# A change to a kernel

A Trainium2 kernel in raw Bass. Each change is traced through the code before it is run; then its result is given, and at the end why.

## The inputs

From the reference program:

~~~python
kernel_name = 'mk_sandwich_d2_jaxref_r8_c09c84'
~~~

The reference program's inputs, by name, type and shape:

~~~text
L0_attn_x: float32 [16, 512, 128]
L0_attn_w_qkv: float32 [3072, 128]
L0_attn_w_out: float32 [128, 1024]
L0_ffn_centroids: float32 [8, 128]
L0_ffn_ln_g: float32 [128]
L0_ffn_ln_b: float32 [128]
L0_ffn_w1: float32 [8, 128, 512]
L0_ffn_b1: float32 [8, 512]
L0_ffn_w2: float32 [8, 512, 128]
L0_ffn_b2: float32 [8, 128]
L1_attn_Wqkv: float32 [128, 384]
L1_attn_bqkv: float32 [384]
L1_attn_Wout: float32 [128, 128]
L1_attn_bout: float32 [128]
L1_ffn_W1: float32 [128, 512]
L1_ffn_b1: float32 [512]
L1_ffn_quantum_phases: float32 [512]
L1_ffn_quantum_weights_real: float32 [512]
L1_ffn_quantum_weights_imag: float32 [512]
L1_ffn_W2: float32 [512, 128]
L1_ffn_b2: float32 [128]
~~~

## The kernel

This version passes the check below. Parts that the changes do not touch are left out, as marked.

~~~python
from collections import namedtuple
from contextlib import ExitStack
import numpy as np
import concourse.bass as bass
from concourse import mybir
F32 = mybir.dt.float32
F32R = mybir.dt.float32r
BF16 = mybir.dt.bfloat16
I32 = mybir.dt.int32
ALU = mybir.AluOpType
ACT = mybir.ActivationFunctionType
AX_X = mybir.AxisListType.X
# ... lines 13 to 16 left out
def l0_attention(nc, x_in, w_l0, wo_l0, rope_l0, masks_q, masks_k, ident_in, x1, mean, comb1):
    NB, T, C = x_in.shape
# ... lines 19 to 25 left out
    QD = 32
# ... lines 27 to 29 left out
    SCALE = HD ** -0.5
    x_v = x_in.rearrange("b (t p) c -> b p t c", p=128)
    with ExitStack() as ctx:
        def sb(name, shape, dt=F32):
            return ctx.enter_context(nc.sbuf_tensor("a_" + name, shape, dt))
        def ps(name, shape):
            return ctx.enter_context(nc.psum_tensor("a_" + name, shape, F32))
        def sem(name):
            return ctx.enter_context(nc.semaphore("a_" + name))
# ... lines 39 to 46 left out
        ones = sb("ones", [128, QD])
# ... lines 48 to 78 left out
        proj = [ps(f"proj{k}", [128, HALF]) for k in range(2)]
        s_ps = [ps(f"s{k}", [128, HALF]) for k in range(2)]
        t_ps = [ps(f"t{k}", [128, HALF]) for k in range(2)]
        o_ps = ps("o", [128, HALF])
        y_ps = ps("y", [128, HALF])
# ... lines 84 to 155 left out
        def program(engine, step):
# ... lines 157 to 159 left out
            with engine.Fori(1, NB // 2 - 1) as i:
# ... lines 161 to 201 left out
        def _(pool):
            nc.gpsimd.memset(neg_half[:], -0.5).then_inc(const_set, 1)
            nc.gpsimd.memset(ones[:], 1.0).then_inc(const_set, 1)
# ... lines 205 to 239 left out
        def _(act):
# ... lines 241 to 274 left out
            def exponentials(m, sm):
                if sm % 2 == 0 and not (isinstance(m, int) and m < 4):
                    act.wait_ge(av_done, m - 2)
                for h in range(2):
# ... lines 279 to 281 left out
                    for c in range(2):
                        rows = slice(64 * c, 64 * c + 64)
                        nc.scalar.activation(dst[rows, :, 64 * c:64 * c + HB], src[rows], ACT.Exp,
                                             scale=SCALE).then_inc(exp_done, 1)
# ... lines 286 to 308 left out
        def _(dve):
# ... lines 310 to 321 left out
            def normalised(b):
                dve.wait_ge(comb_ready, b + 1)
                for t in range(NT):
                    ins = nc.vector.tensor_scalar(xpre[:, t, :], xpre[:, t, :], mv1[:, t, 0:1], comb[:, t:t + 1],
                                                  ALU.subtract, ALU.mult)
                ins.then_inc(xn_ready, 1)
            def turned_low(b, k):
                dve.wait_ge(xnT_hi_ready, b + 1)
                nc.vector.tensor_tensor(xnT_lo[k][:], turn[:], xnT_hi[k][:], ALU.subtract).then_inc(xnT_ready, 1)
# ... lines 331 to 334 left out
            nc.vector.tensor_tensor(w_lo[:], w_whole, w_hi[:], ALU.subtract).then_inc(w_ready, 1)
# ... lines 336 to 348 left out
            def output(b):
                dve.wait_ge(rstd2_ready, b + 1)
                for t in range(NT):
                    ins = nc.vector.tensor_scalar(ysb[:, t, :], ysb[:, t, :], mv2[:, t, 0:1],
                                                  rstd2[:, t:t + 1], ALU.subtract, ALU.mult)
# ... lines 354 to 422 left out
        def _(pe):
# ... lines 424 to 443 left out
            def rows(quad, chunk):
                for t in range(NT):
                    for half in range(2):
                        ins = nc.tensor.matmul(y_ps[:, t * 128:(t + 1) * 128],
                                               oT[:, 2 * (chunk % 2) + half, t * 128:(t + 1) * 128],
                                               wo_sb[:, 2 * chunk + half, :], start=(chunk, t, half) == (0, 0, 0),
                                               stop=True, skip_group_check=True)
# ... lines 451 to 469 left out
            def mask(bank, table):
                for c in range(2):
                    for h in range(2):
                        rows = slice(HD * h, HD * h + HD)
                        nc.tensor.matmul(bank[h][64 * c:64 * c + 64, 0:NT * HB], identb[rows, HD * h:HD * h + HD],
                                         table[rows, c, :], start=True, stop=True, skip_group_check=True)
# ... lines 476 to 483 left out
            def max_scores(s):
                mask(s_ps, mq)
                for t in range(NT):
                    for c in range(2):
                        at = 128 * t + 64 * c
                        for h in range(2):
                            rows = slice(HD * h, HD * h + HD)
                            ins = nc.tensor.matmul(s_ps[h][64 * c:64 * c + 64, HB * t:HB * (t + 1)],
                                                   qB[s % 2][rows, at:at + 64], kB[s % 2][rows, at:at + HB],
                                                   start=False, stop=True, skip_group_check=True)
                            if t == NT - 1 and c == 1:
                                ins.then_inc(s_done, 1)
            def shifted_scores(s):
                mask(t_ps, mk)
                for t in range(NT):
                    for c in range(2):
                        at = 128 * t + 64 * c
                        width = min(HB, T - at)
                        for h in range(2):
                            rows = slice(HD * h, HD * h + HD)
                            nc.tensor.matmul(t_ps[h][64 * c:64 * c + 64, HB * t:HB * t + width],
                                             kT[s % 4][rows, at:at + 64], qT[s % 4][rows, at:at + width],
                                             start=False, stop=True, skip_group_check=True)
            def shifts(m, s):
                pe.wait_ge(max_done, 2 * m + 2)
                for h in range(2):
                    for t in range(NT):
                        def shift(c, first, width, tile, frm):
                            return nc.tensor.matmul(t_ps[h][64 * c:64 * c + 64, first:first + width],
                                                    nmax[s % 2][:, h, tile:tile + 1].to_broadcast([128, 64]),
                                                    identb[:, frm:frm + width], start=False, stop=True,
                                                    skip_group_check=True)
# ... lines 516 to 520 left out
            def sums(k_p):
                for t in range(NT):
                    for i in range(4):
                        ins = nc.tensor.matmul(o_ps[QD * i:QD * (i + 1), 128 * t:128 * t + widths[t]], ones[:],
                                               pT[k_p][i][:, BAND * t:BAND * t + widths[t]], start=t == 0,
                                               stop=t == NT - 1, skip_group_check=True)
                ins.then_inc(den_done, 1)
            def weighted_values(chunk, k_v, k_p, half):
                for t in range(NT):
                    for i in range(4):
                        col = (4 * chunk + i) * HD + QD * half
                        ins = nc.tensor.matmul(o_ps[QD * i:QD * (i + 1), 128 * t:128 * t + widths[t]],
                                               v_sb[k_v][:, t, col:col + QD],
                                               pT[k_p][i][:, BAND * t:BAND * t + widths[t]], start=t == 0,
                                               stop=t == NT - 1, skip_group_check=True)
# ... lines 536 to 551 left out
                    pe.wait_ge(norm_done, 2 * quad + 2)
                    if chunk == 0 and before >= LAG_ROWS + PAIRS:
                        pe.wait_ge(y_copied, batch_of(b, s, LAG_ROWS))
                    rows(quad, chunk)
                if s % 2 == 1 and alive(LAG_REST, before, left):
                    quad, chunk = quad_of(b, s, LAG_REST)
                    pe.wait_ge(norm_done, 2 * quad + 1)
                    weighted_values(chunk, k if s >= LAG_REST else 1 - k, chunk % 2, 1)
                if formed("v", s, left):
                    bv, kv, nv = v_unit(b, k, s)
                    bank = bank_of(b, k, s, "v", before, left)
                    if s == V_FIRST:
                        pe.wait_ge(xnT_ready, bv + 1)
                    value(kv, nv, bank, scores_next)
                else:
                    scores_next()
                if maxima:
                    max_scores((s - LAG_MAX) % PAIRS)
                if shifted:
                    shifted_scores((s - LAG_EXP) % PAIRS)
                    shifts(n - LAG_EXP, (s - LAG_EXP) % PAIRS)
                if s % 2 == 1 and alive(LAG_SUM, before, left):
                    quad, chunk = quad_of(b, s, LAG_SUM)
                    pe.wait_ge(exp_done, 8 * quad + 8)
                    if before >= LAG_SUM + 2:
                        pe.wait_ge(norm_done, 2 * quad)
                    sums(chunk % 2)
                if s % 2 == 0 and alive(LAG_HEAD, before, left):
                    quad, chunk = quad_of(b, s, LAG_HEAD)
                    pe.wait_ge(rden_done, quad + 1)
                    if chunk == 0:
                        use, _, _ = use_of(b if s >= LAG_HEAD else b - 1, k, V_FIRST - 1, "v", left + s - V_FIRST + 1)
                        pe.wait_ge(copied, use + 1)
                    weighted_values(chunk, k if s >= LAG_HEAD else 1 - k, chunk % 2, 0)
            program(pe, step)
def routing(nc, x1, pos, mean, comb, cent_t, ln_g, ln_b, ident_in, ones_in, before_in, sorted_x):
    _, TILES, C = x1.shape
    E = cent_t.shape[1]
    CAP = TILES * 128 // E
    G4 = 4
    DIGITS = 8
    TIES = 3
    with ExitStack() as ctx:
        def sb(name, shape, dt=F32):
            return ctx.enter_context(nc.sbuf_tensor("b_" + name, shape, dt))
        def ps(name, shape):
            return ctx.enter_context(nc.psum_tensor("b_" + name, shape, F32))
        def sem(name):
            return ctx.enter_context(nc.semaphore("b_" + name))
        cent = sb("cent", [128, E])
        gamma = sb("gamma", [128, 1])
        beta = sb("beta", [128, 1])
        ident = sb("ident", [128, 128])
        ones = sb("ones", [128, 128], BF16)
        before = sb("before", [128, 128], BF16)
        zz = [sb(f"zz{k}", [128, G4, C]) for k in range(2)]
        nT = [sb(f"nT{k}", [128, G4 * 128]) for k in range(2)]
        score = sb("score", [128, E, TILES])
        sign = sb("sign", [128, E, TILES], I32)
        key = sb("key", [128, E, TILES], I32)
        half_i = sb("half_i", [128, E, TILES], I32)
        half_j = sb("half_j", [128, E, TILES], I32)
        hi1 = sb("hi1", [128, E, TILES])
        lo1 = sb("lo1", [128, E, TILES])
        free = sb("free", [128, TILES])
        place = sb("place", [128, TILES])
        a1 = sb("a1", [128, TILES])
        b1 = sb("b1", [128, TILES])
        eq = sb("eq", [128, TILES])
        above = sb("above", [128, TILES])
        above2 = sb("above2", [128, TILES])
        tied = sb("tied", [128, TILES], BF16)
        taken = sb("taken", [128, TILES], BF16)
        run = sb("run", [128, TILES])
        rank = sb("rank", [128, TILES])
        junk = sb("junk", [128, TIES, TILES])
        junk3 = sb("junk3", [128, TIES])
        steps = sb("steps", [128, DIGITS, TIES])
        first = sb("first", [128, TIES])
        base = sb("base", [128, 1])
# ... lines 632 to 644 stand in the diff
        zz_ready = sem("zz_ready")
        zz_turned = sem("zz_turned")
        nT_ready = sem("nT_ready")
        sc_done = sem("sc_done")
# ... lines 649 to 654 stand in the diff
        pos_ready = sem("pos_ready")
# ... lines 656 to 661 stand in the diff
                one(m, m % 2)
            with engine.Fori(2, GROUPS // 2) as i:
                for k in range(2):
                    one(2 * i + k, k)
        def at_least(m, n):
            return not isinstance(m, int) or m >= n
        block = ctx.enter_context(nc.Block())
        @block.sync
        def _(sp):
            sp.dma_start(cent[:], cent_t).then_inc(loaded, 16)
            sp.dma_start(gamma[:], ln_g).then_inc(loaded, 16)
            sp.dma_start(beta[:], ln_b).then_inc(loaded, 16)
            sp.dma_start(ident[:], ident_in).then_inc(loaded, 16)
            sp.dma_start(ones[:], ones_in).then_inc(loaded, 16)
            sp.dma_start(before[:], before_in).then_inc(loaded, 16)
        @block.gpsimd
        def _(pool):
            pool.wait_ge(pos_ready, 1)
            for t in range(TILES):
                pool.indirect_dma_start(out=sorted_x, out_offset=bass.IndirectOffsetOnAxis(ap=pos[:, t:t + 1], axis=0),
                                        in_=x1[:, t, :], in_offset=None).then_inc(scattered, 16)
            pool.wait_ge(scattered, 16 * TILES)
        @block.scalar
        def _(act):
            act.wait_ge(loaded, 16 * NLOADS)
            def one(m, k):
                act.wait_ge(zz_turned, m + 1)
                if at_least(m, 2):
# ... lines 690 to 695 stand in the diff
            def scores(m, k):
                pe.wait_ge(nT_ready, m + 1)
                if at_least(m, 2):
                    pe.wait_ge(sc_kept, m - 1)
                for t in range(G4):
                    ins = nc.tensor.matmul(sp_ps[k][:, t * E:(t + 1) * E], nT[k][:, t * 128:(t + 1) * 128], cent[:],
                                           start=True, stop=True)
                ins.then_inc(sc_done, 1)
            def one(m, k):
                pe.wait_ge(zz_ready, m + 1)
                if at_least(m, 2):
                    pe.wait_ge(nT_ready, m - 1)
                for t in range(G4):
                    ins = nc.tensor.transpose(tp[k][:, t * 128:(t + 1) * 128], zz[k][:, t, :], ident[:])
                ins.then_inc(zz_turned, 1)
                if at_least(m, 1):
# ... lines 712 to 725 stand in the diff
        @block.vector
        def _(dve):
            chained = [0]
            def link(ins):
                chained[0] += 1
                ins.then_inc(chain, 1)
                dve.wait_ge(chain, chained[0])
            link(nc.vector.memset(base[:], 0.0))
            nc.vector.memset(free[:], 1.0)
            nc.vector.memset(place[:], 0.0)
# ... lines 736 to 746 stand in the diff
                                      sp_ps[k][:, 0:G4 * E].rearrange("p (t e) -> p e t", e=E)).then_inc(sc_kept, 1)
            def one(m, k):
                if at_least(m, 2):
                    dve.wait_ge(zz_turned, m - 1)
                for u in range(G4):
                    t = m * G4 + u
                    ins = nc.vector.tensor_scalar(zz[k][:, u, :], x1[:, t, :], mean[:, bass.ds(t, 1)],
                                                  comb[:, bass.ds(t, 1)], ALU.subtract, ALU.mult)
                ins.then_inc(zz_ready, 1)
                if at_least(m, 2):
                    kept(m - 2, k)
            groups(dve, one)
            for m in range(GROUPS - 2, GROUPS):
                kept(m, m % 2)
            dve.wait_ge(sc_kept, GROUPS)
            bits = score[:].bitcast(I32)
            link(nc.vector.tensor_scalar(sign[:], bits, 31, -2 ** 31, ALU.arith_shift_right, ALU.bitwise_or))
            link(nc.vector.tensor_tensor(key[:], bits, sign[:], ALU.bitwise_xor))
            nc.vector.tensor_scalar(half_i[:], key[:], 16, 0xffff, ALU.arith_shift_right, ALU.bitwise_and)
# ... lines 766 to 772 stand in the diff
                    step[0] += 1
                    ins.then_inc(chain, 1)
                    dve.wait_ge(chain, PER * e + done + step[0])
                totals = [0]
# ... lines 777 to 796 stand in the diff
                                                                 float(4 ** d), tries_base[:], ALU.mult, ALU.add)
                            step[0] += 2
                            ins.then_inc(chain, 1)
                            nc.vector.scalar_tensor_tensor(thr[:], digit[:], float(4 ** d), thr[:],
                                                           ALU.mult, ALU.add).then_inc(chain, 1)
                            dve.wait_ge(chain, PER * e + done + step[0] - 1)
                        else:
                            link(nc.vector.scalar_tensor_tensor(thr[:], digit[:], 1.0, thr[:], ALU.mult, ALU.add))
                def ranked(flags_done, n):
                    flags_done.then_inc(tied_ready, 1)
                    dve.wait_ge(rank_ready, n)
                    link(nc.vector.tensor_tensor_scan(run[:], one_col[:], all_ps[:, 0:TILES], 0.0, ALU.mult, ALU.add))
                    link(nc.vector.tensor_tensor(run[:], run[:], all_ps[:, 0:TILES], ALU.subtract))
                    link(nc.vector.tensor_tensor(rank[:], run[:], pre_ps[:, 0:TILES], ALU.add))
                if last:
                    ins = nc.vector.tensor_copy(taken[:], free[:])
                    ranked(ins, 2 * e + 1)
# ... lines 814 to 828 stand in the diff
                    link(nc.vector.tensor_tensor(above[:], above[:], above2[:], ALU.add))
                    link(nc.vector.tensor_tensor(eq[:], eq[:], above[:], ALU.add))
                    ins = nc.vector.tensor_copy(taken[:], eq[:])
                    ranked(ins, 2 * e + 2)
                link(nc.vector.scalar_tensor_tensor(run[:], rank[:], base[:], taken[:], ALU.add, ALU.mult))
                nc.vector.tensor_tensor(place[:], place[:], run[:], ALU.add)
# ... lines 835 to 841 stand in the diff
            nc.vector.tensor_copy(pos[:], place[:]).then_inc(pos_ready, 1)
def expert_ffn(nc, sorted_x, w1_d, b1_d, w2_d, b2_d, ln_g, ln_b, ident_in, sorted_out):
    N, C = sorted_x.shape
    E, _, F = w1_d.shape
    CH = 512
    NT = CH // 128
    NF = F // 128
    U = 4
    TURNS = N // CH // U
    assert N // E == 2 * CH
    x_v = sorted_x.rearrange("(n p t) c -> n p t c", p=128, t=NT)
    o_v = sorted_out.rearrange("(n p t) c -> n p t c", p=128, t=NT)
    with ExitStack() as ctx:
        def sb(name, shape, dt=F32):
            return ctx.enter_context(nc.sbuf_tensor("c_" + name + "_", shape, dt))
        def ps(name, shape):
            return ctx.enter_context(nc.psum_tensor("c_" + name + "_", shape, F32))
        def sem(name):
            return ctx.enter_context(nc.semaphore("c_" + name))
        gamma = sb("gamma", [128, 1])
        beta = sb("beta", [128, 1])
        ident = sb("ident", [128, 128])
        w1 = [sb(f"w1_{k}", [128, F]) for k in range(2)]
        w2 = [sb(f"w2_{k}", [128, NF, C]) for k in range(2)]
        b1 = [sb(f"b1_{k}", [128, NF]) for k in range(2)]
        b2 = [sb(f"b2_{k}", [128, 1]) for k in range(2)]
        xs = [sb(f"xs_{k}", [128, NT, C]) for k in range(U)]
        mv = [sb(f"mv_{k}", [128, NT, 2]) for k in range(U)]
        st = [sb(f"st_{k}", [128, NT, 6]) for k in range(2)]
        rstd = [sb(f"rstd_{k}", [128, NT]) for k in range(U)]
        comb = [sb(f"comb_{k}", [128, NT]) for k in range(U)]
        va = sb("va", [128, NT])
        vb = sb("vb", [128, NT])
        neg_half = sb("neg_half", [128, NT])
        zz = [sb(f"zz_{k}", [128, NT, C]) for k in range(2)]
        z = [sb(f"z_{k}", [128, NT, C]) for k in range(U)]
        hT = [sb(f"hT_{k}", [128, CH]) for k in range(2)]
        gT = [sb(f"gT_{k}", [128, NF, CH]) for k in range(2)]
        yT = sb("yT", [128, CH])
        res = sb("res", [128, NT, C])
        resn = sb("resn", [128, NT, C])
        st2 = sb("st2", [128, NT, 6])
        mv2 = sb("mv2", [128, NT, 2])
        ve2 = sb("ve2", [128, NT])
        rstd2 = sb("rstd2", [128, NT])
        mark = sb("mark", [128, 1])
        in_ps = [ps(f"in_{k}", [128, CH]) for k in range(2)]
        h_ps = [ps(f"h_{k}", [128, CH]) for k in range(2)]
        y_ps = [ps(f"y_{k}", [128, CH]) for k in range(2)]
        back_ps = [ps(f"back_{k}", [128, CH]) for k in range(2)]
        loaded = sem("loaded")
        w_in = [sem(f"w_in{k}") for k in range(2)]
        xs_in = [sem(f"xs_in{k}") for k in range(U)]
        const_set = sem("const_set")
        stat_step = sem("stat_step")
        stats = sem("stats")
        rstd_ready = sem("rstd_ready")
        comb_ready = sem("comb_ready")
        zz_ready = sem("zz_ready")
        turned = sem("turned")
        hT_ready = sem("hT_ready")
        h_done = sem("h_done")
        gelu_done = sem("gelu_done")
        y_done = sem("y_done")
        yT_ready = sem("yT_ready")
        back_done = sem("back_done")
        post_step = sem("post_step")
        var2_ready = sem("var2_ready")
        rstd2_ready = sem("rstd2_ready")
        x2_ready = sem("x2_ready")
        stored = sem("stored")
        def chunks(engine, one):
            for u in range(U):
                one(0, u, u == 0, False)
            with engine.Fori(1, TURNS - 1) as i:
                for u in range(U):
                    one(i, u, False, False)
            for u in range(U):
                one(TURNS - 1, u, False, True)
        block = ctx.enter_context(nc.Block())
        @block.sync
        def _(sp):
            def weights(e, k):
                sp.dma_start(w1[k][:], w1_d[e]).then_inc(w_in[k], 16)
                sp.dma_start(w2[k][:], w2_d[e].rearrange("(f p) c -> p f c", p=128)).then_inc(w_in[k], 16)
                sp.dma_start(b1[k][:], b1_d[e]).then_inc(w_in[k], 16)
# ... lines 928 to 948 left out
            with sp.Fori(0, TURNS - 1) as i:
# ... lines 950 to 953 left out
        def _(pool):
# ... lines 955 to 965 left out
            def one(i, u, first, last):
                c = U * i + u
                if not first:
# ... lines 969 to 974 left out
        def _(act):
            def turn_in(c, k):
                act.wait_ge(turned, c + 1)
                nc.scalar.activation(hT[k % 2][:], in_ps[k % 2][:], ACT.Identity, bias=beta[:],
                                     scale=gamma[:]).then_inc(hT_ready, 1)
            act.wait_ge(loaded, 16 * 3)
            turn_in(0, 0)
            def second(c, u):
                act.wait_ge(y_done, c + 1)
                nc.scalar.activation(yT[:], y_ps[u % 2][:], ACT.Identity, bias=b2[u // 2][:]).then_inc(yT_ready, 1)
            def one(i, u, first, last):
# ... lines 986 to 989 left out
                for f in range(NF):
                    act.wait_ge(h_done, NF * c + f + 1)
                    nc.scalar.activation(gT[u % 2][:, f, :], h_ps[f % 2][:], ACT.Gelu_apprx_tanh,
                                         bias=b1[w][:, f:f + 1]).then_inc(gelu_done, 1)
                    if f == 1 and not first:
# ... lines 995 to 1000 left out
        def _(dve):
# ... lines 1002 to 1017 left out
            def normalised(c, k):
                dve.wait_ge(comb_ready, c + 1)
                for t in range(NT):
                    last = nc.vector.tensor_scalar(zz[k % 2][:, t, :], xs[k][:, t, :], mv[k][:, t, 0:1],
                                                   comb[k][:, t:t + 1], ALU.subtract, ALU.mult)
                last.then_inc(zz_ready, 1)
            def plain(c, k):
                dve.wait_ge(rstd_ready, c + 1)
                for t in range(NT):
                    nc.vector.tensor_scalar(z[k][:, t, :], xs[k][:, t, :], mv[k][:, t, 0:1],
                                            rstd[k][:, t:t + 1], ALU.subtract, ALU.mult)
# ... lines 1029 to 1033 left out
            def link(c, k, ins):
                ins.then_inc(post_step, 1)
                dve.wait_ge(post_step, 5 * c + k)
# ... lines 1037 to 1048 left out
            def output(c, u):
                dve.wait_ge(rstd2_ready, c + 1)
                for t in range(NT):
                    ins = nc.vector.tensor_scalar(resn[:, t, :], res[:, t, :], mv2[:, t, 0:1], rstd2[:, t:t + 1],
                                                  ALU.subtract, ALU.mult)
# ... lines 1054 to 1056 left out
            def one(i, u, first, last):
                c = U * i + u
                if not first:
# ... lines 1060 to 1062 left out
                if not first:
# ... lines 1064 to 1073 left out
        def _(pe):
# ... lines 1075 to 1095 left out
            def one(i, u, first, last):
# ... lines 1097 to 1101 left out
                for f in range(NF):
                    if f >= 2 or not first:
# ... lines 1104 to 1106 left out
                    if f == 1 and not first:
                        second(c - 1, (u - 1) % U)
                    if f == 2 and not first:
# ... lines 1110 to 1115 left out
def l1_attention(nc, x, pos, sorted_rows, mean, rstd, wqk_d, wv_d, bqk_d, bv_d, wo_d, bo_d, rope_d, ident_in):
    _, TILES, C = x.shape
    NT = 4
    T = NT * 128
# ... lines 1120 to 1122 left out
    HP = H // 2
# ... lines 1124 to 1149 left out
    with ExitStack() as ctx:
        def sb(name, shape, dt=F32):
            return ctx.enter_context(nc.sbuf_tensor("d_" + name + "_", shape, dt))
        def ps(name, shape):
            return ctx.enter_context(nc.psum_tensor("d_" + name + "_", shape, F32))
        def sem(name):
            return ctx.enter_context(nc.semaphore("d_" + name))
# ... lines 1157 to 1159 left out
        ones = sb("ones", [2 * HP, T], BF16)
# ... lines 1161 to 1168 left out
        whole = [sb(f"whole{k}", [128, T]) for k in range(2)]
# ... lines 1170 to 1199 left out
        s_ps = [ps(f"s{k}", [128, 2, T]) for k in range(2)]
        t_ps = [ps(f"t{k}", [128, T]) for k in range(3)]
        o_ps = ps("o", [128, T])
# ... lines 1203 to 1242 left out
        def turns(engine, step):
# ... lines 1244 to 1246 left out
            with engine.Fori(1, NB // 2 - 1) as i:
# ... lines 1248 to 1264 left out
        for at in range(STAT_IN, STEPS * NB + LAST + 1):
            turn, n = Turn(at // STEPS, 0, 0), at % STEPS
            e = of(turn, n, unit_at(n) - AHEAD)
            if e is not None:
                s_place[unit_at(n), e.n] = len(s_place)
                s_count[unit_at(n), e.n] = max(s_count.values(), default=0) + 2
            for what in due(FOR_DVE, n):
                e = of(turn, n, FOR_DVE[what])
                if e is not None:
                    s_place[what, e.n] = len(s_place)
                    s_count[what, e.n] = max(s_count.values(), default=0) + 1
# ... lines 1276 to 1302 left out
        def _(sp):
# ... lines 1304 to 1307 left out
            for k in range(2):
                sp.dma_start(ks[k][SHIFT:SHIFT + 65:64, :, :], ones[:]).then_inc(stack_set, 16)
# ... lines 1310 to 1337 left out
        def _(pool):
# ... lines 1339 to 1348 left out
            nc.gpsimd.memset(ones[:], 1.0).then_inc(const_set, 1)
# ... lines 1350 to 1352 left out
            def rope_product(e, c):
                pool.wait_ge(t_read, t_done_by(f"q{c}", e))
                nc.gpsimd.tensor_tensor(prod[:, c, :], prod[:, c, :], rope[:, c, :], ALU.mult).then_inc(roped, 1)
                if c % 2:
                    pool.wait_ge(roped, 4 * e.n + c + 1)
                    nc.gpsimd.tensor_tensor(whole[c // 2][:], prod[:, c - 1, :], prod[:, c, :],
# ... lines 1359 to 1370 left out
            def rests(e, side):
                pool.wait_ge(part1, 2 * e.n + side + 1)
                nc.gpsimd.tensor_tensor(rest[side][:], whole[side][:], part[side][:, 0, :],
                                        ALU.subtract).then_inc(rest_ready, 1)
            def third_parts(e, side):
                pool.wait_ge(part2, 2 * e.n + side + 1)
                nc.gpsimd.tensor_tensor(part[side][:, 2, :], rest[side][:], part[side][:, 1, :],
                                        ALU.subtract).then_inc(part3, 1)
# ... lines 1379 to 1427 left out
        def _(act):
# ... lines 1429 to 1438 left out
            def read(what, e):
                first = isinstance(e.n, int) and e.n < 1
                act.wait_ge(t_formed, t_done_by(what, e))
                bank = t_bank(what, e)
                if what == "turn_in":
                    if not first:
                        act.wait_ge(t_formed, t_done_by("v", earlier(e)))
                    nc.scalar.copy(zT[:], bank[:]).then_inc(t_read, 1)
                if what[0] == "q":
                    c = int(what[1])
                    if c % 2 == 0 and not first:
                        act.wait_ge(whole_ready, 2 * (e.n - 1) + c // 2 + 1)
                    nc.scalar.activation(prod[:, c, :], bank[:], ACT.Identity, bias=bqk[:, c:c + 1]).then_inc(t_read, 1)
                if what == "v":
                    if not first:
# ... lines 1454 to 1457 left out
                if what == "y":
                    if not first:
                        act.wait_ge(yn_ready, 2 * e.n)
                    nc.scalar.copy(yb[:].rearrange("p t c -> p (t c)"), bank[:]).then_inc(t_read, 1)
            def step(turn, n):
# ... lines 1463 to 1477 left out
                for side in range(2):
                    e = of(turn, n, FIRST_PART[side])
                    if e is not None:
# ... lines 1481 to 1483 left out
                        nc.scalar.copy(part[side][:, 0, :], whole[side][:]).then_inc(part1, 1)
# ... lines 1485 to 1490 left out
        def _(dve):
# ... lines 1492 to 1496 left out
            def aggregated(st, mv, ve, step_sem, done, n):
# ... lines 1498 to 1503 left out
                nc.vector.tensor_scalar(ve[:], mv[:, :, 1], 1e-5, None, ALU.add).then_inc(done, 1)
            def normalised(e, half):
# ... lines 1506 to 1509 left out
                for t in range(2 * half, 2 * half + 2):
                    ins = nc.vector.tensor_scalar(zz[:, t, :], x[:, NT * e.n + t, :], mv1[e.k][:, t, 0:1],
                                                  rstd1[e.k][:, t:t + 1], ALU.subtract, ALU.mult)
# ... lines 1513 to 1537 left out
            def output(e, half):
# ... lines 1539 to 1542 left out
                for t in range(2 * half, 2 * half + 2):
                    ins = nc.vector.tensor_scalar(yn[:, t, :], yb[:, t, :], mv2[:, t, 0:1], rstd2[:, t:t + 1],
                                                  ALU.subtract, ALU.mult)
# ... lines 1546 to 1616 left out
        def _(pe):
# ... lines 1618 to 1678 left out
            def weighted(e, g, kt, halves):
# ... lines 1680 to 1685 left out
                for half in halves:
                    cols = slice(half * T // 2, (half + 1) * T // 2)
                    for i in range(GH):
                        ins = nc.tensor.matmul(o_ps[HC * i:HC * (i + 1), cols], v[e.k][:, kt, g * GH + i, :],
                                               pT[kt][i // 2][:, i % 2, cols], start=(kt, half) == (0, 0),
                                               stop=(kt, half) == (NT - 1, 1), skip_group_check=True)
                if halves[-1] == 1:
                    ins.then_inc(av_done, 1)
            def step(turn, n):
# ... lines 1695 to 1721 left out
                for g in range(NG):
                    for at, kt, halves in VALUES:
                        e = of(turn, n, UNITS * g + at)
                        if e is not None:
                            weighted(e, g, kt, halves)
# ... lines 1727 to 1730 left out
def l1_ffn(nc, x, mean, rstd, w1_d, b1_d, phase_d, real_d, imag_d, w2_d, b2_d, ident_in, out):
    _, TILES, C = x.shape
# ... lines 1733 to 1735 left out
    F = w1_d.shape[1]
    NF = F // 128
    U = 2
    TURNS = NCH // U
    INV = 1.0 / (2 * np.pi)
    MAGIC = 1.5 * 2.0 ** 23
    P1 = 6.28125
    P2 = float(np.float32(int((2 * np.pi - P1) * 2 ** 21) / 2 ** 21))
    P3 = float(np.float32(2 * np.pi - P1 - P2))
# ... lines 1745 to 1747 left out
    with ExitStack() as ctx:
        def sb(name, shape, dt=F32):
            return ctx.enter_context(nc.sbuf_tensor("e_" + name + "_", shape, dt))
        def ps(name, shape):
            return ctx.enter_context(nc.psum_tensor("e_" + name + "_", shape, F32))
        def sem(name):
            return ctx.enter_context(nc.semaphore("e_" + name))
        w1 = sb("w1", [128, F])
        w2 = sb("w2", [128, NF, C])
        b1 = sb("b1", [128, NF])
# ... lines 1758 to 1767 left out
        whole = sb("whole", [128, NF])
# ... lines 1769 to 1791 left out
        in_ps = ps("in", [128, CH])
        h_ps = [ps(f"h{k}", [128, CH]) for k in range(NF)]
        y_ps = [ps(f"y{k}", [128, CH]) for k in range(U)]
        loaded = sem("loaded")
        const_set = sem("const_set")
        chain = sem("chain")
# ... lines 1798 to 1818 left out
        def chunks(engine, one):
            for c in range(2 * U):
                one(c, c // U, c % U, c, NCH - c)
            with engine.Fori(2, TURNS - 1) as i:
# ... lines 1823 to 1828 left out
        def _(sp):
            for dst, src in ((ident, ident_in), (w1, w1_d), (phase, phase_d), (b1, b1_d), (real, real_d), (imag, imag_d),
                             (b2, b2_d), (w2, w2_d.rearrange("(f p) c -> p f c", p=128))):
                sp.dma_start(dst[:], src).then_inc(loaded, 16)
            with sp.Fori(0, TURNS) as i:
# ... lines 1834 to 1866 left out
        def _(act):
            act.wait_ge(angles, 1)
            nc.scalar.activation(sine[:], theta[:], ACT.Sin, scale=TURN)
            nc.scalar.activation(cosine[:], quarter[:], ACT.Sin, scale=TURN).then_inc(sines, 1)
# ... lines 1871 to 1873 left out
            def rows(c, k):
# ... lines 1875 to 1877 left out
                for t in range(NT):
                    ins = nc.scalar.activation(yn[k][:, t, :], y_ps[k][:, t * C:(t + 1) * C], ACT.Identity,
                                               bias=shift2[k][:, t:t + 1], scale=rstd2[k][:, t:t + 1])
# ... lines 1881 to 1883 left out
            def angle(c, f):
                act.wait_ge(h_done, NF * c + f + 1)
                nc.scalar.activation(turns[f][:], h_ps[f][:], ACT.Identity, bias=offset[:, f:f + 1],
                                     scale=0.1 * INV).then_inc(turns_ready, 1)
            def sin(c, f):
                act.wait_ge(frac_ready, NF * c + f + 1)
                nc.scalar.activation(sn[f % 2][:], frac[f % 2][:], ACT.Sin, scale=TURN).then_inc(sin_ready, 1)
            def relu(c, k, f):
# ... lines 1892 to 1894 left out
                nc.scalar.activation(gT[k][:, f, :], pre[f % 2][:], ACT.Relu, bias=b1[:, f:f + 1]).then_inc(relu_done, 1)
# ... lines 1896 to 1917 left out
        def _(dve):
            chained = [0]
            def link(ins):
                chained[0] += 1
                ins.then_inc(chain, 1)
                dve.wait_ge(chain, chained[0])
            def normalised(c, k):
                if not (isinstance(c, int) and c < U):
                    dve.wait_ge(turned, c - 1)
                for t in range(NT):
                    n = NT * c + t
                    ins = nc.vector.tensor_scalar(zz[k][:, t, :], x[:, n, :], mean[:, bass.ds(n, 1)],
                                                  rstd[:, bass.ds(n, 1)], ALU.subtract, ALU.mult)
# ... lines 1931 to 1935 left out
            link(nc.vector.tensor_scalar(kk[:], kk[:], MAGIC, None, ALU.subtract))
# ... lines 1937 to 1940 left out
            link(nc.vector.tensor_scalar(kk[:], red[1][:], MAGIC, MAGIC, ALU.add, ALU.subtract))
            link(nc.vector.tensor_tensor(theta[:], red[1][:], kk[:], ALU.subtract))
            link(nc.vector.tensor_scalar(quarter[:], theta[:], 0.25, None, ALU.add))
            link(nc.vector.tensor_scalar(whole[:], quarter[:], MAGIC, MAGIC, ALU.add, ALU.subtract))
            nc.vector.tensor_tensor(quarter[:], quarter[:], whole[:], ALU.subtract).then_inc(angles, 1)
# ... lines 1946 to 1950 left out
            nc.vector.scalar_tensor_tensor(offset[:], b1[:], 0.1 * INV, theta[:], ALU.mult, ALU.add).then_inc(factors, 1)
# ... lines 1952 to 1967 left out
            def fraction(c, f):
                k = f % 2
                dve.wait_ge(turns_ready, NF * c + f + 1)
                nc.vector.tensor_scalar(near[k][:], turns[f][:], MAGIC, MAGIC, ALU.add,
                                        ALU.subtract).then_inc(near_ready, 1)
                dve.wait_ge(near_ready, NF * c + f + 1)
                nc.vector.tensor_tensor(frac[k][:], turns[f][:], near[k][:], ALU.subtract).then_inc(frac_ready, 1)
# ... lines 1975 to 1995 left out
        def _(pe):
# ... lines 1997 to 2013 left out
            def second(c, k, f):
# ... lines 2015 to 2019 left out
                for t in range(NT):
                    ins = nc.tensor.matmul(y_ps[k][:, t * C:(t + 1) * C], gT[k][:, f, t * 128:(t + 1) * 128],
                                           w2[:, f, :], start=False, stop=True, skip_group_check=True)
# ... lines 2023 to 2036 left out
def program(nc, a, out, B, T, C):
    TILES = B * T // 128
    sorted_x = nc.dram_tensor("sorted_x", (B * T, C), F32).ap()
    sorted_x2 = nc.dram_tensor("sorted_x2", (B * T, C), F32).ap()
    with ExitStack() as ctx:
# ... lines 2042 to 2048 left out
        routing(nc, x, pos, mean, comb, a["centroids"], a["ln_g"], a["ln_b"], a["ident"], a["ones"], a["before"], sorted_x)
# ... lines 2050 to 2072 left out
def l1_constants(T, heads, head_dim):
# ... lines 2074 to 2078 left out
    scale = head_dim ** -0.5
    return np.stack([cos2 * scale, sin2 * scale, cos2, sin2], axis=1).astype(np.float32)
# ... lines 2081 to 2093 left out
def kernel(L0_attn_x, L0_attn_w_qkv, L0_attn_w_out, L0_ffn_centroids, L0_ffn_ln_g, L0_ffn_ln_b, L0_ffn_w1, L0_ffn_b1,
# ... lines 2095 to 2108 left out
    B, T, C = x.shape
# ... lines 2110 to 2112 left out
    give("ones", np.ones((128, 128), bf))
    give("before", np.triu(np.ones((128, 128)), 1).astype(bf))
# ... lines 2115 to 2120 left out
    E, _, F = np.asarray(L0_ffn_w1).shape
# ... lines 2122 to 2125 left out
    give("e_b1", np.asarray(L0_ffn_b1).reshape(E, F // 128, 128).transpose(0, 2, 1))
    give("e_w2", np.asarray(L0_ffn_w2))
    give("e_b2", np.asarray(L0_ffn_b2).reshape(E, C, 1))
# ... lines 2129 to 2146 left out
~~~

## The check

Each version is built for the chip and then run in the instruction-level simulator with its race detector on. The run must end, and the outputs must be finite and agree with the reference within bounds. A version can fail by a data race, a semaphore race, a deadlock, NaN or inf, wrong values, a read of memory that it has not written, or a refusal by the build. The simulator fills memory that was never written with NaN and refuses most reads of bytes that still belong to an earlier tile.

## Change 1, to the kernel above

~~~diff
--- before.py
+++ after.py
@@ -632,13 +632,17 @@
         thr = [sb(f"thr{k}", [128, 1]) for k in range(2)]
         tries = sb("tries", [128, TIES])
         tries_base = sb("tries_base", [128, TIES])
-        count = sb("count", [128, TIES], BF16)
+        count = sb("count", [128, TIES - 1], BF16)
+        signs = sb("signs", [128, 1], BF16)
+        junk_s = sb("junk_s", [128, TILES])
+        minus_half = sb("minus_half", [128, 128], BF16)
+        halves = sb("halves", [128, 1], BF16)
         digit = sb("digit", [128, 1])
         need = [sb(f"need{k}", [128, 1]) for k in range(3)]
         one_col = sb("one_col", [128, TILES])
         tp = [ps(f"tp{k}", [128, 512]) for k in range(2)]
         sp_ps = [ps(f"sp{k}", [128, 512]) for k in range(2)]
-        tot = ps("tot", [128, 512])
+        tot = [ps(f"tot{k}", [128, 512]) for k in range(2)]
         pre_ps = ps("pre", [128, 512])
         all_ps = ps("all", [128, 512])
         loaded = sem("loaded")
@@ -649,6 +653,8 @@
         sc_kept = sem("sc_kept")
         chain = sem("chain")
         cnt_ready = sem("cnt_ready")
+        signs_ready = sem("signs_ready")
+        set_ready = sem("set_ready")
         tot_ready = sem("tot_ready")
         tied_ready = sem("tied_ready")
         rank_ready = sem("rank_ready")
@@ -656,6 +662,8 @@
         scattered = sem("scattered")
         NLOADS = 6
         CNT = 2 * DIGITS + 2
+        PER = 6 * DIGITS + 14
+        DONE = 5
         GROUPS = TILES // G4
         def groups(engine, one):
             for m in range(4):
@@ -690,6 +698,17 @@
                     act.wait_ge(sc_done, m - 1)
                 nc.scalar.activation(nT[k][:], tp[k][:], ACT.Identity, bias=beta[:], scale=gamma[:]).then_inc(nT_ready, 1)
             groups(act, one)
+            def signed(values, e, n, link):
+                act.wait_ge(chain, PER * e + DONE + link)
+                with nc.allow_low_precision(reason="whole numbers up to 64"):
+                    nc.scalar.activation(junk_s[:], values, ACT.Sign, bias=tries[:, TIES - 1:TIES], scale=-1.0,
+                                         accum_out=signs[:]).then_inc(signs_ready, 1)
+                act.wait_ge(signs_ready, 2 * DIGITS * e + n + 1)
+            with act.Fori(0, E - 1) as e:
+                for d in range(DIGITS):
+                    signed(a1[:], e, d, 1 + 3 * d if d else 2)
+                for d in range(DIGITS):
+                    signed(b1[:], e, DIGITS + d, 3 * (DIGITS + 1 + d) if d else 3 * DIGITS + 4)
         @block.tensor
         def _(pe):
             pe.wait_ge(loaded, 16 * NLOADS)
@@ -712,14 +731,27 @@
                     scores(m - 1, 1 - k)
             groups(pe, one)
             scores(GROUPS - 1, 1)
+            pe.wait_ge(set_ready, 1)
             def ranks(flags, n):
                 pe.wait_ge(tied_ready, n)
                 nc.tensor.matmul(pre_ps[:, 0:TILES], before[:], flags[:], start=True, stop=True)
                 nc.tensor.matmul(all_ps[:, 0:TILES], ones[:], flags[:], start=True, stop=True).then_inc(rank_ready, 1)
             with pe.Fori(0, E - 1) as e:
                 for n in range(CNT):
-                    pe.wait_ge(cnt_ready, CNT * e + n + 1)
-                    nc.tensor.matmul(tot[:, 0:TIES], ones[:], count[:], start=True, stop=True).then_inc(tot_ready, 1)
+                    tot_n = tot[n % 2]
+                    if n % (DIGITS + 1) < DIGITS:
+                        nc.tensor.matmul(tot_n[:, 2:3], ones[:], halves[:], start=True, stop=True,
+                                         skip_group_check=True)
+                        pe.wait_ge(cnt_ready, CNT * e + n + 1)
+                        nc.tensor.matmul(tot_n[:, 0:2], ones[:], count[:], start=True, stop=True,
+                                         skip_group_check=True)
+                        pe.wait_ge(signs_ready, 2 * DIGITS * e + n - n // (DIGITS + 1) + 1)
+                        nc.tensor.matmul(tot_n[:, 2:3], minus_half[:], signs[:], start=False, stop=True,
+                                         skip_group_check=True).then_inc(tot_ready, 1)
+                    else:
+                        pe.wait_ge(cnt_ready, CNT * e + n + 1)
+                        nc.tensor.matmul(tot_n[:, 0:2], ones[:], count[:], start=True, stop=True,
+                                         skip_group_check=True).then_inc(tot_ready, 1)
                 ranks(tied, 2 * e + 1)
                 ranks(taken, 2 * e + 2)
             ranks(taken, 2 * (E - 1) + 1)
@@ -736,11 +768,14 @@
             nc.vector.memset(one_col[:], 1.0)
             nc.vector.memset(need[0][:], float(CAP))
             nc.vector.memset(count[:], 0.0)
+            nc.vector.memset(halves[:], TILES / 2.0)
             for d in range(DIGITS):
                 for k in range(TIES):
-                    nc.vector.memset(steps[:, d, k:k + 1], float((k + 1) * 4 ** d))
+                    nc.vector.memset(steps[:, d, k:k + 1], (k + 1) * 4.0 ** d - (0.5 if k == TIES - 1 else 0.0))
             for k in range(TIES):
-                nc.vector.memset(first[:, k:k + 1], float((k + 1) * 4 ** (DIGITS - 1) + 1))
+                nc.vector.memset(first[:, k:k + 1],
+                                 (k + 1) * 4.0 ** (DIGITS - 1) + (0.5 if k == TIES - 1 else 1.0))
+            nc.vector.memset(minus_half[:], -0.5).then_inc(set_ready, 1)
             def kept(m, k):
                 dve.wait_ge(sc_done, m + 1)
                 nc.vector.tensor_copy(score[:, :, bass.ds(m * G4, G4)],
@@ -766,7 +801,8 @@
             link(nc.vector.tensor_scalar(half_j[:], key[:], 0xffff, None, ALU.bitwise_and))
             nc.vector.tensor_scalar(hi1[:], half_i[:], 1.0, None, ALU.add)
             link(nc.vector.tensor_scalar(lo1[:], half_j[:], 1.0, None, ALU.add))
-            done = chained[0]
+            assert chained[0] == DONE
+            done = DONE
             def expert(e, last):
                 step = [0]
                 def link(ins):
@@ -777,20 +813,21 @@
                 def total(ins):
                     totals[0] += 1
                     ins.then_inc(cnt_ready, 1)
-                    return lambda: dve.wait_ge(tot_ready, CNT * e + totals[0])
+                    tot_n = tot[(totals[0] - 1) % 2]
+                    return tot_n, lambda: dve.wait_ge(tot_ready, CNT * e + totals[0])
                 def search(values, needed, thr):
                     nc.vector.memset(thr[:], 1.0)
                     link(nc.vector.tensor_copy(tries[:], first[:]))
                     for d in reversed(range(DIGITS)):
-                        for k in range(TIES):
+                        for k in range(TIES - 1):
                             ins = nc.vector.tensor_scalar(junk[:, k, :], values, tries[:, k:k + 1], None, ALU.is_ge,
                                                           ALU.add, accum_out=count[:, k:k + 1])
-                        wait_total = total(ins)
+                        tot_n, wait_total = total(ins)
                         dve.wait_ge(chain, PER * e + done + step[0])
                         if d:
                             nc.vector.tensor_scalar(tries_base[:], steps[:, d - 1, :], thr[:], None, ALU.add)
                         wait_total()
-                        link(nc.vector.tensor_scalar(junk3[:], tot[:, 0:TIES], needed[:], None, ALU.is_ge,
+                        link(nc.vector.tensor_scalar(junk3[:], tot_n[:, 0:TIES], needed[:], None, ALU.is_ge,
                                                      ALU.add, accum_out=digit[:]))
                         if d:
                             ins = nc.vector.scalar_tensor_tensor(tries[:], digit[:].to_broadcast([128, TIES]),
@@ -814,15 +851,17 @@
                 else:
                     link(nc.vector.tensor_tensor(a1[:], hi1[:, e, :], free[:], ALU.mult))
                     search(a1[:], need[0], thr[0])
-                    total(nc.vector.tensor_scalar(above[:], a1[:], thr[0][:], None, ALU.is_gt, ALU.add,
-                                                  accum_out=count[:, 0:1]))()
+                    tot_n, wait_total = total(nc.vector.tensor_scalar(above[:], a1[:], thr[0][:], None, ALU.is_gt, ALU.add,
+                                                                   accum_out=count[:, 0:1]))
+                    wait_total()
                     nc.vector.tensor_scalar(eq[:], a1[:], thr[0][:], None, ALU.is_equal)
-                    link(nc.vector.tensor_tensor(need[1][:], need[0][:], tot[:, 0:1], ALU.subtract))
+                    link(nc.vector.tensor_tensor(need[1][:], need[0][:], tot_n[:, 0:1], ALU.subtract))
                     link(nc.vector.tensor_tensor(b1[:], eq[:], lo1[:, e, :], ALU.mult))
                     search(b1[:], need[1], thr[1])
-                    total(nc.vector.tensor_scalar(above2[:], b1[:], thr[1][:], None, ALU.is_gt, ALU.add,
-                                                  accum_out=count[:, 0:1]))()
-                    nc.vector.tensor_tensor(need[2][:], need[1][:], tot[:, 0:1], ALU.subtract)
+                    tot_n, wait_total = total(nc.vector.tensor_scalar(above2[:], b1[:], thr[1][:], None, ALU.is_gt, ALU.add,
+                                                                   accum_out=count[:, 0:1]))
+                    wait_total()
+                    nc.vector.tensor_tensor(need[2][:], need[1][:], tot_n[:, 0:1], ALU.subtract)
                     ins = nc.vector.tensor_scalar(tied[:], b1[:], thr[1][:], None, ALU.is_equal)
                     ranked(ins, 2 * e + 1)
                     link(nc.vector.scalar_tensor_tensor(eq[:], rank[:], need[2][:], tied[:], ALU.is_lt, ALU.mult))
@@ -835,7 +874,6 @@
                 nc.vector.tensor_tensor(free[:], free[:], taken[:], ALU.subtract)
                 link(nc.vector.tensor_scalar(base[:], base[:], float(CAP), None, ALU.add))
                 assert last or (step[0] == PER and totals[0] == CNT)
-            PER = 6 * DIGITS + 14
             with dve.Fori(0, E - 1) as e:
                 expert(e, False)
             expert(E - 1, True)
~~~

### Trace

1. The hunks, in order.
 - Allocation: `count` narrows to [128, 2]. New SBUF: `signs`, `junk_s`, `minus_half`, `halves`. `tot` becomes two PSUM tensors.
 - Semaphores `signs_ready` and `set_ready` are added. `PER` moves up and `DONE = 5` is set.
 - ScalarE gains `signed`, 16 per expert.
 - TensorE gains a wait on `set_ready`, a matmul of `halves`, a matmul of `signs`, and bank `tot[n % 2]`.
 - VectorE setup: `halves` = TILES/2, the third column of `steps` and `first` drops by 0.5, `minus_half` = -0.5.
 - VectorE search: two counts instead of three; `total` returns the bank and a wait; `need[1]` and `need[2]` read `tot_n`.

2. Space. PSUM holds `tp` 2, `sp_ps` 2, `tot` 2, `pre_ps` 1, `all_ps` 1, each 512 fp32 = 2 KiB: 8 banks, exactly the chip's number. Does the caller hold another? `expert_ffn` itself takes 2+2+2+2 = 8 banks in the same program, so eight are free at that level. SBUF grows by a few hundred bytes per partition.

3. Is `DONE` right? The links are base 1, sign 2, key 3, `half_j` 4, `lo1` 5. The assert holds.

4. Do ScalarE's chain targets name the right `tries`? Per expert: a1 is link 1, the copy of `first` is 2. In the first trip `junk3` makes 3, `tries` 4, `thr` 5. Trip j has `junk3` at 3+3j and the next `tries` at 4+3j. The code waits 2, then 4, 7, ..., 22 for d = 7. The last `junk3` is 24 and `thr` 25. Then `need[1]` is 26, b1 27, the second copy of `first` 28 = 3*8+4. Then `tries` 30 = 3*(8+1+1), up to 48 = 3*16. The search ends at 51, ranks reach 54, eq 55, above 56, eq 57, ranks 60, run 61, base 62 = 6*8+14. All match.

5. Can ScalarE read `tries`, a1 or b1 while VectorE rewrites them? `tot_ready` is incremented by the `signs` matmul, which waits for `signs_ready`. VectorE writes new `tries` only after `wait_total()`. The same chain protects `signs`: ScalarE's next write waits for a link that follows `tot_ready`. `junk_s` is guarded by ScalarE's own wait on `signs_ready`. Closed.

6. The counts of `signs_ready`: expert e, n = 0 waits 16e+1, n = 7 waits 16e+8. For n = 9, n//9 = 1, so 16e+9; n = 17 takes the else branch; n = 16 waits 16e+16. ScalarE makes 16 per expert over E-1 experts, as PE consumes. No deadlock appears.

7. PSUM collisions: the `halves` matmul for n is issued before `cnt_ready` n+1. Could VectorE still be reading bank n%2? Its last reader is total n-2. PE has already passed `cnt_ready` for n-1, incremented after the linked read of total n-2. For n = 9 on bank 1, the earlier reader is `junk3` of n = 7, linked before `above`. Across experts, `CNT` = 18 is even. Bank 1's unlinked `need[2]` read precedes `tied` on VectorE, whose `tied_ready` PE awaits. Only the other bank is touched meanwhile.

8. Arithmetic of the intended count. Sign of (tries - value) with tries at a half-integer is never 0. The sum is less minus greater, so count = TILES/2 - signs/2 per partition. `halves` is 32 for 64 tiles, and sums up to 64 are exact in bf16. Bias pointer `tries[:, 2:3]` and the accumulator output are legal on ScalarE. `halves` and `minus_half` are written before `set_ready`, the last memset in VectorE order. The intent is sound, provided that column 2 adds both terms.

9. Does it add? The three matmuls of one trip go to one bank:
 - `matmul(tot_n[:, 2:3], ones[:], halves[:], start=True ...)`
 - `matmul(tot_n[:, 0:2], ones[:], count[:], start=True ...)`
 - `matmul(tot_n[:, 2:3], minus_half[:], signs[:], start=False ...)`
 The Trainium skill's PSUM page says that a first-of-group matmul clears the written bits of the whole 2 KiB bank over the quadrants that it writes, whichever columns it names. All three write 128 partitions, hence all four quadrants. After the first, the bit of column 2 is set and its data is 64*TILES. The second clears all bits of the bank and sets those of columns 0 and 1. The third finds column 2 clear and overwrites. Column 2 becomes -0.5 * sum(signs) = true count - 64*TILES. `skip_group_check=True` silences the group check, and the page says that the chip raises no error. This occurs on every schedule, since PE matmuls complete in order.

10. The effect. `assert N // E == 2 * CH` gives CAP = 1024. With 64 tiles (the code's "whole numbers up to 64") N = 8192 and E = 8. The third flag needs a true count of at least 4096+1024 = 5120. Around a threshold where the count is near 1024 it never fires, so a base-4 digit that should be 3 becomes 2. `thr` comes out too low.

11. Follow a low high-half `thr`. `above` then counts at least 1024 rows, so `need[1]` <= 0, and `need[2]` <= 0 selects no ties. `taken` is `above` plus `above2`, often more than 1024. `base` still advances by exactly CAP. Ranks past 1024 overlap the next expert's places. The last expert takes what is left of `free`, fewer than 1024, and places them from base 7168. The tail rows of `sorted_x` get no scatter.

12. Can places run out of range? Each expert takes at least CAP while enough rows are free, so remaining rows are at most N - base and place stays below N. Two scatters may share a row, with no order between them; whether the detector follows the runtime indices does not show in the code.

13. Who reads the unwritten tail? `expert_ffn` views all of `sorted_x` as chunks `x_v`, and its chunk loop covers `TURNS` * U chunks, the whole array. `sorted_x` is a fresh DRAM tensor, filled only by the scatters, so the tail is NaN. The rows are loaded with the rest, hence NaN on the way, even though no token's `pos` names them.

14. Weighing. Semaphores, banks and chain targets hold. The certain fault is the second `start=True`, which drops the `halves` term. Its first visible effect should be NaN rows entering the expert stage. Finite wrong values are the next likeliest form, if NaN stayed confined to unused rows; a race report on duplicate rows is less likely. Forecast: failure by NaN.

Verdict before the run: it produces NaN or inf (chance of passing: 7 in 100).

### Result

The version failed with a data race.

~~~text
RaceCondition: Single-core race (core 0)
WRITE(sorted_x) without proper synchronization with prior op WRITE(sorted_x) that updates b_scattered to 16, but this WRITE only waited on b_scattered >= 0. Both are SDMA packets (numbered per (queue, engine) ring, over the whole run, in the order their producers registered them): prior is packet #0 on SWDGE queue 0 (qPoolDynamic) engine 9; current is packet #13 on SWDGE queue 0 (qPoolDynamic) engine 0: different SDMA engines of one queue, and nothing but a waited semaphore orders packets across engines. Remedy: wait the earlier DMA's semaphore before issuing the later one, or keep every packe [cut]
Prior Instruction I-9532 :  PL DMACopy out=[dt.float32@sorted_x_set:[[128, 8192], [1, 128]]] in=[dt.float32@x_tokens_set:[[8192, 128], [1, 128]], dt.int32@pos_set:[[64, 128], [1, 1]], R[Pool_last_index_9530]] queue=qPoolDynamic mode=Copy oob_is_err=True cce_op=AluOpType.bypass single_packet=False ant_dge_precooked=False  update:S[b_scattered]+=16
Current Instruction I-9571 :  PL DMACopy out=[dt.float32@sorted_x_set:[[128, 8192], [1, 128]]] in=[dt.float32@x_tokens_set+1664:[[8192, 128], [1, 128]], dt.int32@pos_set+13:[[64, 128], [1, 1]], R[Pool_last_index_9569]] queue=qPoolDynamic mode=Copy oob_is_err=True cce_op=AluOpType.bypass single_packet=False ant_dge_precooked=False  update:S[b_scattered]+=16
~~~

## Trying a fix

Step 9 found it: the `count` matmul's `start=True` drops the `halves` term. Two writes of `sorted_x` (I-9532, column 0 of `pos`; I-9571, column 13) met through overlapping places, as steps 11 and 12 feared; packets #0 and #13 ran on engines 9 and 0. The message is cut.

~~~diff
--- before.py
+++ after.py
@@ -744,5 +744,5 @@
                                          skip_group_check=True)
                         pe.wait_ge(cnt_ready, CNT * e + n + 1)
-                        nc.tensor.matmul(tot_n[:, 0:2], ones[:], count[:], start=True, stop=True,
+                        nc.tensor.matmul(tot_n[:, 0:2], ones[:], count[:], start=False, stop=True,
                                          skip_group_check=True)
                         pe.wait_ge(signs_ready, 2 * DIGITS * e + n - n // (DIGITS + 1) + 1)
~~~

The `halves` matmul alone now clears the bank. `count` finds columns 0 and 1 clear and overwrites them; `signs` finds column 2 set and adds, giving 4096 minus half the sign sum. Correct digits make each expert take 1024 rows at distinct places, so the scatters no longer meet. No semaphore count or space total changes. The remaining risk is a second fault in the ScalarE path, such as the sign accumulator, hidden until now; a pass is likely. Chance of passing: 90 in 100.

The patched version passed the check.

The run confirms that keeping column 2's bit cures the count: one flag changed, and the race is gone with no scatter touched. That the shared places came from overlapping experts remains inferred, since no places were printed; the patched version was not run on a chip. It adds no wait and gives up no part of the change. The ScalarE path that the forecast doubted held as well.

## Why change 1 failed

The Trainium skill's PSUM page gives the rule: a `start=True` matmul clears the written bits of its whole 2 KiB bank over the quadrants written. Before the change, one matmul wrote all of `tot[:, 0:TIES]` and nothing was summed across matmuls. The scatters never waited for one another; distinct places protected them, and do so again after the patch.

A chip would be harmed: the same bit rule is measured on trn2.

The trace in hindsight. Steps 9 to 11 reached the real cause, and step 12 reached the duplicate rows. Step 14 went wrong by calling a race on them "less likely" and putting NaN from step 13 first.

Step 12 left open whether the detector follows runtime indices. The printed code gave strong evidence. All scatters name the same `out=sorted_x` and none waits for another, yet the starting kernel passes with the race detector on. A detector that compared whole tensors would have been expected to object there too, so the rows named by `pos` very likely mattered.

Order of events pointed the same way: the scatters write `sorted_x` in `routing`, before `expert_ffn` can read an unwritten tail.

Step 6 named only n = 17 for the else branch; n = 8 takes it too, since 8 % 9 = 8. Its waits are unaffected.

To carry over. When a PSUM sum is built by several matmuls, check that no `start=True` matmul into the same bank and any of the same quadrants, whatever its columns, falls between the first term and the last. If the wrong count feeds scatter indices, test for duplicate rows among unordered DMAs before looking at later readers.
